# A change to a kernel

A Trainium2 kernel in raw Bass. Each change is traced through the code before it is run; then its result is given, and at the end why.

## The inputs

From the reference program:

~~~python
kernel_name = 'mk_adj_resnorm_d1_adj_r2_368dfd'
_drawn_inputs = setup_inputs
def setup_inputs(seed: int=0):
    np.random.seed(seed)
    _w = jnp.asarray
    def _rec_inputs():
        import jax
        import jax.numpy as jnp
        _gk = jax.random.key(seed)
        x = -0.0005963 + 1.001 * jax.random.normal(jax.random.fold_in(_gk, 1), (2048, 256), jnp.float32)
        _a = jax.random.bernoulli(jax.random.fold_in(_gk, 2), 0.0078125, (2048, 2048))
        _a = jnp.logical_or(_a, jnp.swapaxes(_a, -1, -2))
        _a = jnp.logical_or(_a, jnp.eye(2048, dtype=bool))
        _af = _a.astype(jnp.float32)
        adj = _af
        return (x, adj)
    x, adj = _rec_inputs()
    def _L0_gnn_setup():
        import jax, jax.numpy as jnp
        import numpy as np
        N = 3072
        D_IN = 256
        D_OUT = 256
        DENSITY = 0.005
        key = jax.random.key(seed)
        ks = jax.random.split(key, 12)
        x = jax.random.normal(ks[0], (N, D_IN), dtype=jnp.float32)
        adj_a = (jax.random.uniform(ks[1], (N, N)) < DENSITY).astype(jnp.float32)
        adj_b = (jax.random.uniform(ks[2], (N, N)) < DENSITY).astype(jnp.float32)
        W_sa = jax.random.normal(ks[3], (D_IN, D_OUT), dtype=jnp.float32) * (1.414 / np.sqrt(D_IN + D_OUT))
        a_sa = jax.random.normal(ks[4], (1, 2 * D_OUT), dtype=jnp.float32) * (1.414 / np.sqrt(1 + 2 * D_OUT))
        stdv = 1.0 / np.sqrt(D_OUT)
        W_gcnb = jax.random.uniform(ks[5], (D_IN, D_OUT), minval=-stdv, maxval=stdv, dtype=jnp.float32)
        b_gcnb = jax.random.uniform(ks[6], (D_OUT,), minval=-stdv, maxval=stdv, dtype=jnp.float32)
        s = 1.0 / np.sqrt(2 * D_IN)
        Wa = jax.random.uniform(ks[7], (1, 2 * D_IN), minval=-s, maxval=s, dtype=jnp.float32)
        ba = jax.random.uniform(ks[8], (1,), minval=-s, maxval=s, dtype=jnp.float32)
        Wb = jax.random.uniform(ks[9], (1, 2 * D_IN), minval=-s, maxval=s, dtype=jnp.float32)
        bb = jax.random.uniform(ks[10], (1,), minval=-s, maxval=s, dtype=jnp.float32)
        return {'x': x, 'adj_a': adj_a, 'adj_b': adj_b, 'W_sa': W_sa, 'a_sa': a_sa, 'W_gcnb': W_gcnb, 'b_gcnb': b_gcnb, 'Wa': Wa, 'ba': ba, 'Wb': Wb, 'bb': bb}
    _L0_gnn_all = _L0_gnn_setup()
    _L0_gnn_in = {k: v for k, v in _L0_gnn_all.items() if k in ('W_sa', 'a_sa', 'W_gcnb', 'b_gcnb', 'Wa', 'ba', 'Wb', 'bb')}
    del _L0_gnn_all
    return {'x': x, 'adj': adj, 'L0_gnn_W_sa': _L0_gnn_in['W_sa'], 'L0_gnn_a_sa': _L0_gnn_in['a_sa'], 'L0_gnn_W_gcnb': _L0_gnn_in['W_gcnb'], 'L0_gnn_b_gcnb': _L0_gnn_in['b_gcnb'], 'L0_gnn_Wa': _L0_gnn_in['Wa'], 'L0_gnn_ba': _L0_gnn_in['ba'], 'L0_gnn_Wb': _L0_gnn_in['Wb'], 'L0_gnn_bb': _L0_gnn_in['bb']}
def setup_inputs(seed=0):
    import zlib
    import numpy as np
    out = dict(_drawn_inputs(seed))
    spreads = {}
    factors = {'L0_gnn_a_sa': 5.401, 'L0_gnn_b_gcnb': 8.0, 'L0_gnn_Wa': 4.394}
    for name, (base, spread) in spreads.items():
        noise = np.random.default_rng([zlib.crc32(name.encode()), seed]).standard_normal(out[name].shape)
        drawn = base * np.exp(spread * noise) if base else spread * noise
        out[name] = jnp.asarray(drawn.astype(out[name].dtype))
    for name, factor in factors.items():
        out[name] = (out[name] * factor).astype(out[name].dtype)
    return out
~~~

## The kernel

This version passes the check below. Parts that the changes do not touch are left out, as marked.

~~~python
from contextlib import ExitStack
import math
import concourse.bass as bass
from concourse import mybir
F32 = mybir.dt.float32
F16 = mybir.dt.float16
BF16 = mybir.dt.bfloat16
ALU = mybir.AluOpType
ACT = mybir.ActivationFunctionType
AX = mybir.AxisListType
MAXABS = bass.bass_isa.ReduceOp.absmax
MAX = bass.bass_isa.ReduceOp.max
P = 128
N = 2048
D = 256
KT = D // P
JT = N // P
IB = 512
NB = N // IB
IT = IB // P
GJ = 4
NG = JT // GJ
RC = 2 * D + 4
HC = D + 1
G0 = D + 2
GC = D + 2
ST = 8
SF = 8
# ... lines 29 to 39 stand in the diff
FSHIFT = 14 * math.log(2.0)
XTOP = 2.0 ** 14
RDOWN = 2.0 ** -21
TINY = 1e-30
UNSCALE = 1.0 / (XTOP * XTOP * RDOWN)
def graph_layer(nc, xT, xrows, adjT, w_rhs, w_small, w_saT, a_cols, b_row, gate_bias, expo, out):
    with ExitStack() as ctx:
        def sb(name, shape, dt):
            return ctx.enter_context(nc.sbuf_tensor(name, shape, dt))
        def psum(name):
            return ctx.enter_context(nc.psum_tensor(name, [P, 512], F32))
        def sem(name):
            return ctx.enter_context(nc.semaphore(name))
        x_t = sb("x_t", [P, KT, N], F32)
        x_parts = sb("x_parts", [P, 2, KT * N], F16)
        x_hi, x_lo = x_parts[:, 0, :], x_parts[:, 1, :]
        w_f = sb("w_f", [P, KT, 2 * D], F32)
        w_hi = sb("w_hi", [P, KT, 2 * D], F16)
        w_lo = sb("w_lo", [P, KT, 2 * D], F16)
# ... lines 59 to 81 stand in the diff
        nsr = sb("nsr", [P, JT], F32)
        nsr_top = sb("nsr_top", [P, 1], F32)
        shift = sb("shift", [P, 1], F32)
        expo_b = sb("expo_b", [P, JT], F32)
# ... lines 86 to 92 left out
        bg = sb("bg", [P, D], F32)
        halfpow = sb("halfpow", [P, IT], F32)
        u_f = sb("u_f", [P, JT, 2], F32)
        sl_wide = sb("sl_wide", [P, N], F32)
        adj = sb("adj", [P, NB * JT * IB], F16)
        f_32 = sb("f_32", [P, SF, IB], F32)
        f_hi = sb("f_hi", [P, ST, IB], F16)
        f_lo = sb("f_lo", [P, ST, IB], F16)
# ... lines 101 to 108 left out
        gcn_s = late[:, IT * (D + GC):IT * (D + 2 * GC)].rearrange("p (t d) -> p t d", t=IT)
# ... lines 110 to 125 left out
        rstd = sb("rstd", [P, IT], F32)
        nmr = sb("nmr", [P, IT], F32)
        att = [psum(f"att{i}") for i in range(IT)]
        gcn = [psum(f"gcn{i}") for i in range(IT)]
# ... lines 130 to 156 stand in the diff
        expo_set = sem("expo_set")
        q_done = sem("q_done")
        wh_done = sem("wh_done")
        w_split = sem("w_split")
        xh_done = sem("xh_done")
        xl_done = sem("xl_done")
        r_done = sem("r_done")
        rh_done = sem("rh_done")
        rl_done = sem("rl_done")
# ... lines 166 to 169 left out
        fh_done = sem("fh_done")
        fl_done = sem("fl_done")
        gcn_sums = sem("gcn_sums")
        sums_done = sem("sums_done")
        unit_used = sem("unit_used")
        att_out = sem("att_out")
        gcn_out = sem("gcn_out")
# ... lines 177 to 185 left out
        half_added = sem("half_added")
        mixb_done = sem("mixb_done")
        res_done = sem("res_done")
        stats_done = sem("stats_done")
# ... lines 190 to 203 stand in the diff
            return r[:, t, 0:2 * G0].rearrange("p (h d) -> p h d", h=2)[:, :, 0:D]
        def wait_sums(eng, b, it):
            if it == IT - 1 and not (isinstance(b, int) and b == NB - 1):
                eng.wait_ge(unit_used, b * JT + JT)
            else:
# ... lines 209 to 225 stand in the diff
                sp.dma_start(out[:, bass.ds(b * IT, IT), :],
                             x_r[:, bass.ds(b * IT, IT), :]).then_inc(stored, 16)
            for m in range(JT - IT, JT):
                if m < JT - 1:
                    sp.wait_ge(res_out, m + 1)
                else:
                    sp.wait_ge(last_out, 1)
                sp.dma_start(out[:, m, :], x_r[:, m, :]).then_inc(stored, 16)
            sp.wait_ge(stored, (NB - 1 + IT) * 16)
        @block.gpsimd
        def _(pool):
            def load_adj(n):
                pool.dma_start(adj[:, n * GJ * IB:(n + 1) * GJ * IB],
                               adjT[:, n * GJ * IB:(n + 1) * GJ * IB]).then_inc(adj_dma[n % 4], 16)
# ... lines 240 to 254 stand in the diff
            nc.gpsimd.partition_all_reduce(shift[:], nsr_top[:], P, MAX).then_inc(shift_done, 1)
            load_adj(2)
            load_adj(3)
            for n in range(4, NB * NG):
                load_adj(n)
                landed(n - 3)
            for n in range(NB * NG - 3, NB * NG):
                landed(n)
            pool.wait_ge(rows_loaded, 16)
            for g in range(NB):
                rows = slice(g * IT, (g + 1) * IT)
                nc.gpsimd.tensor_scalar(x_r[:, rows, :], x_r[:, rows, :], 0.5, None, ALU.add).then_inc(half_added, 1)
            pool.wait_ge(misc_loaded, 16 * 3)
            with pool.Fori(0, NB - 1) as b:
# ... lines 269 to 275 left out
        def _(act):
            def exp_f(b, jt):
                nc.scalar.activation(f_32[:, jt % SF, :], sl_wide[:, bass.ds(b * IB, IB)], ACT.Exp,
                                     bias=expo_b[:, jt:jt + 1], scale=-(1.0 - LEAK)).then_inc(exp_done, 1)
            def cast_f(p, jt):
                act.wait_ge(f32_done, 2 * p + 2)
                if not isinstance(p, int) or 2 * p >= ST:
                    act.wait_ge(unit_used, 2 * p - ST + 2)
                nc.scalar.copy(f_hi[:, jt % ST:jt % ST + 2, :], f_32[:, jt % SF:jt % SF + 2, :])\
                  .then_inc(fh_done, 1)
            def pair(p, b, jt):
                exp_f(b, jt)
# ... lines 288 to 320 stand in the diff
                if t == S6_AFTER + 2:
# ... lines 322 to 328 stand in the diff
                if t in CAST_AT:
                    cast_f(CAST_AT.index(t), 2 * CAST_AT.index(t))
            for p in range(PRE, JT // 2):
                pair(p, 0, 2 * p)
            def sums_copy(b):
                for it in range(IT):
                    wait_sums(act, b, it)
                    nc.scalar.copy(gcn_s[:, it, :], gcn[it][:, 0:GC]).then_inc(gcn_out, 1)
                    nc.scalar.copy(att_s[:, it, 0:HC], att[it][:, 0:HC]).then_inc(att_out, 1)
            def normalise(b):
                act.wait_ge(norm_set, b + 1)
                for it in range(IT):
                    nc.scalar.activation(x_r[:, bass.ds(b * IT + it, 1), :], res[:, it, :], ACT.Identity,
                                         scale=rstd[:, it:it + 1], bias=nmr[:, it:it + 1]).then_inc(res_out, 1)
            def tanh_gates(b):
                act.wait_ge(z_set, b + 1)
                nc.scalar.activation(th_z[:], z[:], ACT.Tanh, scale=0.5).then_inc(thz_done, 1)
            def gated_gcn(b, it, gates):
                act.wait_ge(mixa_done, b * IT + it + 1)
                act.wait_ge(gate_set, gates)
                nc.scalar.activation(mix_b[:, it, :], mix_a[:, it, :], ACT.Copy,
                                     scale=gate[:, it, 1:2]).then_inc(mixb_done, 1)
# ... lines 351 to 357 stand in the diff
                    if h == 2:
                        sums_copy(b - 1)
                    if h == 3:
                        tanh_gates(b - 1)
# ... lines 362 to 367 left out
            with act.Fori(1, NB - 1) as b:
# ... lines 369 to 371 left out
            cast_f(NB * JT // 2 - 1, JT - 2)
            normalise(NB - 2)
            def gate_tanh(it):
                act.wait_ge(z_set, NB + it)
                nc.scalar.activation(th_z[:, it, :], z[:, it, :], ACT.Tanh, scale=0.5).then_inc(thz_done, 1)
            def tile_normalise(it):
                act.wait_ge(norm_set, NB + it)
                nc.scalar.activation(x_r[:, (NB - 1) * IT + it, :], res[:, it, :], ACT.Identity,
                                     scale=rstd[:, it:it + 1], bias=nmr[:, it:it + 1]).then_inc(res_out, 1)
# ... lines 381 to 394 left out
        def _(dve):
            chain = [0]
            def link(ins):
                chain[0] += 1
                ins.then_inc(dve_step, 1)
                dve.wait_ge(dve_step, chain[0])
            def masked_f(n, b, jt):
                dve.wait_ge(exp_done, n + 1)
                nc.vector.scalar_tensor_tensor(
                    out=f_32[:, jt % SF, :], in0=f_32[:, jt % SF, :], scalar=cap[:, jt:jt + 1],
                    in1=adj[:, bass.ds((b * JT + jt) * IB, IB)],
                    op0=ALU.min, op1=ALU.mult).then_inc(f32_done, 1)
            def low_part(p, jt):
                dve.wait_ge(fh_done, p + 1)
                if not isinstance(p, int) or 2 * p >= ST:
                    dve.wait_ge(unit_used, 2 * p - ST + 2)
                nc.vector.tensor_tensor(f_lo[:, jt % ST:jt % ST + 2, :], f_32[:, jt % SF:jt % SF + 2, :],
                                        f_hi[:, jt % ST:jt % ST + 2, :], ALU.subtract).then_inc(fl_done, 1)
            def masks(p, b, jt):
                if jt % GJ == 0:
                    dve.wait_ge(adj_ready, b * NG + jt // GJ + 1)
                masked_f(2 * p, b, jt)
                masked_f(2 * p + 1, b, jt + 1)
            def pair(p, b, jt):
                if not isinstance(p, int) or p >= PRE + 2:
                    low_part(p - 2, (jt - 4) % JT)
                masks(p, b, jt)
# ... lines 422 to 489 stand in the diff
                link(nc.vector.tensor_copy(r_hi[:, :, G0 + D:G0 + D + 2], u_f[:]))
                nc.vector.tensor_tensor(r_lo[:, :, G0 + D:G0 + D + 2], u_f[:], r_hi[:, :, G0 + D:G0 + D + 2],
                                        ALU.subtract).then_inc(r_cols, 1)
                dve.wait_ge(misc_loaded, 16 * 3)
                for c in range(2):
                    nc.vector.tensor_scalar(zc[:, :, c], s6[:, :, 2 + c], zbias[:, c:c + 1], None, ALU.add)
            def exponents():
                dve.wait_ge(shift_done, 1)
                nc.vector.tensor_scalar(expo_q[:], shift[:], -FSHIFT, None, ALU.add)
                nc.vector.tensor_scalar(expo_c[:], nsr[:], shift[:], FSHIFT, ALU.subtract, ALU.add)
                nc.vector.tensor_scalar(expo_b[:], s6[:, :, 5], -1.0, None, ALU.mult).then_inc(dve_step, 1)
                chain[0] += 1
# ... lines 502 to 508 stand in the diff
                    out=halves(r_lo, t), in0=r_bank(t), scalar=down(t),
                    in1=halves(r_hi, t), op0=ALU.mult, op1=ALU.subtract).then_inc(rl_done, 1)
                if t == S6_AFTER:
                    small_columns()
                if t == S6_AFTER + 1:
                    exponents()
                if t == S6_AFTER + 2:
                    dve.wait_ge(cap_done, 1)
                if t in MASK_AT:
                    masks(MASK_AT.index(t), 0, 2 * MASK_AT.index(t))
                if t in LOW_AT:
                    low_part(LOW_AT.index(t), 2 * LOW_AT.index(t))
            dve.wait_ge(q_done, 1)
            nc.vector.tensor_scalar(q_un[:], q[:], unscale[:], None, ALU.mult)
            for p in range(PRE, JT // 2):
                pair(p, 0, 2 * p)
            base = chain[0]
            LINKS = 7
            def block_link(b, k, ins):
                ins.then_inc(dve_step, 1)
# ... lines 529 to 535 stand in the diff
                block_link(b, 0, nc.vector.tensor_tensor(den[:], att_s[:, :, D], q[:, bass.ds(b * IT, IT)],
                                                         ALU.mult))
                block_link(b, 1, nc.vector.tensor_scalar(den[:], den[:], EPS_SUM, None, ALU.add))
                block_link(b, 2, nc.vector.reciprocal(rden[:], den[:]))
                block_link(b, 3, nc.vector.tensor_tensor(alpha[:], rden[:], q_un[:, bass.ds(b * IT, IT)],
                                                         ALU.mult))
            def gates_out(b):
                dve.wait_ge(thz_done, b + 1)
                nc.vector.tensor_scalar(gate[:], th_z[:], 0.5, 0.5, ALU.mult, ALU.add).then_inc(gate_set, 1)
                dve.wait_ge(gate_set, b + 1)
                block_link(b, 4, nc.vector.tensor_tensor(alpha2[:], alpha[:], gate[:, :, 0], ALU.mult))
            def gcn_message(it, gcn_in):
                nc.vector.scalar_tensor_tensor(out=mix_a[:, it, :], in0=gcn_in, scalar=unscale[:], in1=bg[:],
                                               op0=ALU.mult, op1=ALU.add).then_inc(mixa_done, 1)
            def mix_att(b, it, att_in):
                dve.wait_ge(mixb_done, b * IT + it + 1)
                nc.vector.scalar_tensor_tensor(out=mix_c[:, it, :], in0=att_in, scalar=alpha2[:, it:it + 1],
                                               in1=mix_b[:, it, :], op0=ALU.mult,
# ... lines 554 to 561 left out
            def variance(b):
# ... lines 563 to 569 left out
                nc.vector.scalar_tensor_tensor(out=var_eps[:], in0=diff2[:], scalar=0.25, in1=var_in[:],
                                               op0=ALU.mult, op1=ALU.add).then_inc(var_set, 1)
            def norm_bias(b):
                dve.wait_ge(rstd_done, b + 1)
                nc.vector.scalar_tensor_tensor(out=nmr[:], in0=mean[:], scalar=-1.0, in1=rstd[:], op0=ALU.mult,
                                               op1=ALU.mult).then_inc(norm_set, 1)
            dve.wait_ge(half_added, NB)
            def block_steps(b):
                for h in range(JT // 2):
# ... lines 579 to 585 left out
                    if h == 5:
                        for it in range(IT):
                            mix_att(b - 1, it, att_s[:, it, 0:D])
# ... lines 589 to 592 left out
            with dve.Fori(1, NB - 1) as b:
# ... lines 594 to 597 left out
            low_part(NB * JT // 2 - 2, JT - 4)
            low_part(NB * JT // 2 - 1, JT - 2)
            chain[0] = base + (NB - 1) * LINKS
            def mark(ins):
                chain[0] += 1
                ins.then_inc(dve_step, 1)
# ... lines 604 to 610 stand in the diff
                gate_input(it)
                gcn_message(it, gcn[it][:, 0:D])
            def gates_of(it):
                dve.wait_ge(thz_done, NB + it)
                nc.vector.tensor_scalar(gate[:, it, :], th_z[:, it, :], 0.5, 0.5, ALU.mult,
                                        ALU.add).then_inc(gate_set, 1)
            def tile_steps(it):
                m, one = (NB - 1) * IT + it, slice(it, it + 1)
                wait_sums(dve, NB - 1, it)
                den_set = mark(nc.vector.tensor_scalar(den[:, one], att[it][:, D:D + 1], q[:, m:m + 1], EPS_SUM,
                                                       ALU.mult, ALU.add))
# ... lines 622 to 624 left out
                rden_set = mark(nc.vector.reciprocal(rden[:, one], den[:, one]))
                dve.wait_ge(dve_step, rden_set)
                alpha_set = mark(nc.vector.tensor_scalar(alpha2[:, one], rden[:, one], q_un[:, m:m + 1],
                                                         gate[:, it, 0:1], ALU.mult, ALU.mult))
                dve.wait_ge(dve_step, alpha_set)
                mix_att(NB - 1, it, att[it][:, 0:D])
# ... lines 631 to 640 left out
            def tile_norm_bias(it):
                one = slice(it, it + 1)
                dve.wait_ge(rstd_done, NB + it)
                nc.vector.scalar_tensor_tensor(out=nmr[:, one], in0=mv[:, it, 0:1], scalar=-1.0,
                                               in1=rstd[:, one], op0=ALU.mult, op1=ALU.mult)\
                  .then_inc(norm_set, 1)
            def normalise_last():
                it = IT - 1
                dve.wait_ge(rstd_done, NB + it)
                nc.vector.tensor_scalar(x_r[:, JT - 1, :], res[:, it, :], mv[:, it, 0:1], rstd[:, it:it + 1],
                                        ALU.subtract, ALU.mult).then_inc(last_out, 1)
# ... lines 652 to 660 left out
        def _(pe):
            pe.wait_ge(v_loaded, 16 * 3)
            for k in range(KT):
                for dk in range(KT):
# ... lines 665 to 677 stand in the diff
                        pe.wait_ge(w_split, k + 1)
                    xs = slice(k * N + t * P, k * N + (t + 1) * P)
                    for i, (xx, ww) in enumerate(((x_hi, w_hi), (x_hi, w_lo), (x_lo, w_hi))):
                        ins = nc.tensor.matmul(out_ap, xx[:, xs], ww[:, k, :],
                                               start=(k == 0 and i == 0), stop=(k == KT - 1 and i == 2))
                return ins
            def small_products(m):
                for k in range(KT):
                    xs = slice(k * N + m * P, k * N + (m + 1) * P)
                    nc.tensor.matmul(gcn[1][:, 12 * m:12 * m + 12], x_hi[:, xs], w6_parts[:, k, :],
                                     start=(k == 0), stop=False, skip_group_check=True)
                    ins = nc.tensor.matmul(gcn[1][:, 12 * m:12 * m + 6], x_lo[:, xs], w6_parts[:, k, 0:6],
                                           start=False, stop=(k == KT - 1), skip_group_check=True)
                return ins
# ... lines 692 to 709 stand in the diff
            def adj_part(b, jt, it):
                a = adj[:, bass.ds((b * JT + jt) * IB + it * P, P)]
                if jt == 0:
                    pe.wait_ge(gcn_out, b * IT + it + 1)
                nc.tensor.matmul(gcn[it][:, 0:GC], a, r_hi[:, jt, G0:RC], start=(jt == 0), stop=False,
                                 skip_group_check=True)
                return nc.tensor.matmul(gcn[it][:, 0:GC], a, r_lo[:, jt, G0:RC], start=False,
                                        stop=(jt == JT - 1), skip_group_check=True)
            def high_part(b, jt, it):
                f = f_hi[:, jt % ST, it * P:(it + 1) * P]
                if jt == 0:
                    pe.wait_ge(rl_done, JT - IT + it + 1)
                    pe.wait_ge(att_out, b * IT + it + 1)
                nc.tensor.matmul(att[it][:, 0:HC], f, r_hi[:, jt, 0:HC], start=(jt == 0), stop=False,
                                 skip_group_check=True)
                nc.tensor.matmul(att[it][:, 0:D], f, r_lo[:, jt, 0:D], start=False, stop=False,
                                 skip_group_check=True)
            def low_part(b, jt, it):
                ins = nc.tensor.matmul(att[it][:, 0:HC], f_lo[:, jt % ST, it * P:(it + 1) * P],
                                       r_hi[:, jt, 0:HC], start=False, stop=(jt == JT - 1),
                                       skip_group_check=True)
                if jt == JT - 1 and (it < IT - 1 or b is last):
                    ins.then_inc(sums_done, 1)
                return ins
            def unit(b, jt):
                pe.wait_ge(rl_done, max(jt + 1, JT - IT))
                if jt % GJ == 0:
                    pe.wait_ge(adj_ready, b * NG + jt // GJ + 1)
                if jt in (0, JT - 1):
                    for it in range(IT):
                        adj_part(b, jt, it)
                        if it == 0:
                            pe.wait_ge(fh_done, b * (JT // 2) + jt // 2 + 1)
                            pe.wait_ge(fl_done, b * (JT // 2) + jt // 2 + 1)
                        high_part(b, jt, it)
                        ins = low_part(b, jt, it)
                else:
                    for it in range(IT):
                        adj_part(b, jt, it)
                    pe.wait_ge(fh_done, b * (JT // 2) + jt // 2 + 1)
                    for it in range(IT):
                        high_part(b, jt, it)
                    pe.wait_ge(fl_done, b * (JT // 2) + jt // 2 + 1)
# ... lines 753 to 759 stand in the diff
                unit(last, jt).then_inc(unit_used, 1)
            pe.wait_ge(adj_ready, NB * NG)
            def tail_adj(it):
                for jt in range(JT - TAIL, JT):
                    ins = adj_part(last, jt, it)
                ins.then_inc(gcn_sums, 1)
            tail_adj(0)
            for it in range(IT):
# ... lines 768 to 771 left out
                for jt in range(JT - TAIL, JT):
                    if it == 0:
                        pe.wait_ge(fh_done, (last * JT + jt) // 2 + 1)
                    high_part(last, jt, it)
                    if it == 0:
                        pe.wait_ge(fl_done, (last * JT + jt) // 2 + 1)
                    low_part(last, jt, it)
# ... lines 779 to 809 left out
~~~

## The check

Each version is built for the chip and then run in the instruction-level simulator with its race detector on. The run must end, and the outputs must be finite and agree with the reference within bounds. A version can fail by a data race, a semaphore race, a deadlock, NaN or inf, wrong values, a read of memory that it has not written, or a refusal by the build. The simulator fills memory that was never written with NaN and refuses most reads of bytes that still belong to an earlier tile. The race detector takes semaphore waits and drains, with what follows from them, as order. Queue order serves between TensorE's matmuls and transposes, except in the row-tile case below; on another engine it does not order a compute instruction's write after an earlier compute instruction's read, whatever the distance. It also counts as data races, when nothing orders them, two engines on one PSUM bank and 32-partition quadrant, reads included; two matmuls from different row tiles of one tiling mode into one bank and quadrant; and two Pool instructions in which different Q7 cores both read or both write the same 16 partitions, the cores being counted from each operand's start partition. A wait on an engine's compute instruction covers its earlier compute instructions. Most reads of SBUF or PSUM bytes last written under another tensor's name are refused, padding included.

## Change 1, to the kernel above

~~~diff
--- before.py
+++ after.py
@@ -29,11 +29,15 @@
 LEAK = 0.01
 EPS_SUM = 1e-5
 EPS_VAR = 1e-5
-S6_AFTER = 3
-EXP_AT = (5, 8)
-MASK_AT = (6, 9)
-CAST_AT = (8, 11)
-LOW_AT = (10, 13)
+CUT = (0, 3, 7, 11, 16)
+NC = len(CUT) - 1
+S6_AFTER = 6
+ROW_AFTER = 8
+EXP_AT = (14, 15)
+MASK_AT = (14, 15)
+CAST_AT = ()
+LOW_AT = ()
+LEAD = 8
 PRE = len(EXP_AT)
 TAIL = 7
 GCN_BESIDE = {0: 2, 2: 3}
@@ -59,23 +63,21 @@
         w6 = sb("w6", [P, KT, 6], F32)
         wsat = sb("wsat", [P, KT, D], F32)
         acols = sb("acols", [P, KT, 2], F32)
-        ones = sb("ones", [P, P], F32)
-        vl_wide = sb("vl_wide", [P, KT, P], F32)
-        peaks_x = sb("peaks_x", [P, NB], F32)
-        peak_x = sb("peak_x", [P, 2], F32)
+        ident = sb("ident", [P, P], F32)
+        sl_cols = sb("sl_cols", [P, JT], F32)
+        sl_rows = sb("sl_rows", [JT, P], F32)
+        peaks_x = sb("peaks_x", [P, NC], F32)
         peaks_w = sb("peaks_w", [P, 2], F32)
-        peak_w = sb("peak_w", [P, 2], F32)
-        top_x = sb("top_x", [P, 2], F32)
+        top_x = sb("top_x", [P, NC + 1], F32)
         top_w = sb("top_w", [P, 2], F32)
-        inv_x = sb("inv_x", [P, 2], F32)
-        inv_w = sb("inv_w", [P, 2], F32)
-        scale_x = sb("scale_x", [P, 2], F32)
-        r_first = sb("r_first", [P, 1], F32)
+        scale_x = sb("scale_x", [P, NC + 1], F32)
+        r_down = sb("r_down", [P, NC], F32)
         scale_w = sb("scale_w", [P, 2], F32)
         w6_parts = sb("w6_parts", [P, KT, 12], F16)
         w6_hi, w6_lo = w6_parts[:, :, 0:6], w6_parts[:, :, 6:12]
-        unscale6 = sb("unscale6", [P, 2], F32)
+        unscale6 = sb("unscale6", [P, NC], F32)
         unscale = sb("unscale", [P, 1], F32)
+        unscale_z = sb("unscale_z", [P, 1], F32)
         rscale = sb("rscale", [P, 1], F32)
         s6_low = sb("s6_low", [P, JT, 6], F32)
         s6 = sb("s6", [P, JT, 6], F32)
@@ -130,27 +132,31 @@
         v_loaded = sem("v_loaded")
         w_loaded = sem("w_loaded")
         misc_loaded = sem("misc_loaded")
-        x_loaded = [sem(f"x_loaded{c}") for c in range(NB)]
-        peak_parts = sem("peak_parts")
+        x_loaded = [sem(f"x_loaded{c}") for c in range(NC)]
+        sl_stored = sem("sl_stored")
+        sl_ready = [sem(f"sl_ready{i}") for i in range(2)]
+        sl_picked = sem("sl_picked")
+        sl_turned = sem("sl_turned")
+        sl_in_rows = sem("sl_in_rows")
+        ident_set = sem("ident_set")
         rows_loaded = sem("rows_loaded")
         adj_dma = [sem(f"adj_dma{i}") for i in range(4)]
         adj_ready = sem("adj_ready")
-        ones_set = sem("ones_set")
         v_done = sem("v_done")
         v_copied = sem("v_copied")
-        vl_set = sem("vl_set")
         s6_done = sem("s6_done")
         s6_copied = sem("s6_copied")
-        sl_done = sem("sl_done")
-        sl_copied = sem("sl_copied")
         peak_w_done = sem("peak_w_done")
+        peak_6_done = sem("peak_6_done")
         peak_x_done = sem("peak_x_done")
         top_w_done = sem("top_w_done")
+        top_6_done = sem("top_6_done")
         top_x_done = sem("top_x_done")
         dve_step = sem("dve_step")
         scale_w_set = sem("scale_w_set")
         scale_x_set = sem("scale_x_set")
-        r_first_set = sem("r_first_set")
+        r_down_set = sem("r_down_set")
+        scale_6_set = sem("scale_6_set")
         w6_split = sem("w6_split")
         nsr_top_done = sem("nsr_top_done")
         shift_done = sem("shift_done")
@@ -190,14 +196,17 @@
         res_out = sem("res_out")
         last_out = sem("last_out")
         stored = sem("stored")
+        sl_dram = nc.dram_tensor("sl_dram", (JT, P), F32, kind="Internal").ap()
         block = ctx.enter_context(nc.Block())
         x_hi3 = x_hi.rearrange("p (k i) -> p k i", k=KT)
         x_lo3 = x_lo.rearrange("p (k i) -> p k i", k=KT)
         r_banks = [*att, *gcn[2:]]
-        def chunk_scale(c):
-            return scale_x[:, min(c, 1):min(c, 1) + 1]
+        def chunk(t):
+            return sum(t >= cut for cut in CUT[1:-1])
+        def cols(c):
+            return slice(CUT[c] * P, CUT[c + 1] * P)
         def down(t):
-            return r_first[:] if t < IT else RDOWN
+            return r_down[:, chunk(t):chunk(t) + 1]
         def r_bank(t):
             return r_banks[t % len(r_banks)][:].rearrange("p (h d) -> p h d", h=2)
         def halves(r, t):
@@ -209,17 +218,19 @@
                 eng.wait_ge(sums_done, b * (IT - 1) + it + 1)
         @block.sync
         def _(sp):
-            sp.dma_start(wsat[:], w_saT).then_inc(v_loaded, 16)
-            sp.dma_start(acols[:], a_cols).then_inc(v_loaded, 16)
-            sp.dma_start(w6[:, :, 0:4], w_small).then_inc(v_loaded, 16)
-            for c in range(NB):
-                if c == NB - 1:
-                    sp.dma_start(w_f[:], w_rhs).then_inc(w_loaded, 16)
-                sp.dma_start(x_t[:, :, c * IB:(c + 1) * IB], xT[:, :, c * IB:(c + 1) * IB]).then_inc(x_loaded[c], 16)
+            for c in range(NC):
+                sp.dma_start(x_t[:, :, cols(c)], xT[:, :, cols(c)]).then_inc(x_loaded[c], 16)
             sp.dma_start(zbias[:], gate_bias.partition_broadcast(P)).then_inc(misc_loaded, 16)
             sp.dma_start(bg[:], b_row.partition_broadcast(P)).then_inc(misc_loaded, 16)
             sp.dma_start(halfpow[:], expo.partition_broadcast(P)).then_inc(misc_loaded, 16)
-            sp.wait_ge(adj_ready, NG)
+            sp.wait_ge(sl_in_rows, 1)
+            sp.dma_start(sl_dram, sl_rows[:]).then_inc(sl_stored, 16)
+            sp.wait_ge(sl_stored, 16)
+            for half, tiles in enumerate((slice(0, IT), slice(IT, JT))):
+                sp.dma_start(sl_wide[:, tiles.start * P:tiles.stop * P],
+                             sl_dram[tiles, :].rearrange("t p -> (t p)").partition_broadcast(P))\
+                  .then_inc(sl_ready[half], 16)
+            sp.wait_ge(adj_ready, 2 * NG)
             sp.dma_start(x_r[:], xrows).then_inc(rows_loaded, 16)
             with sp.Fori(0, NB - 1) as b:
                 sp.wait_ge(res_out, b * IT + IT)
@@ -240,15 +251,23 @@
             def landed(n):
                 pool.wait_ge(adj_dma[n % 4], 16 * (n // 4 + 1))
                 pool.sem_inc(adj_ready, 1)
-            def top_of_x(g):
-                pool.wait_ge(peak_x_done, g + 1)
-                nc.gpsimd.partition_all_reduce(top_x[:, g:g + 1], peak_x[:, g:g + 1], P,
+            def top_of_x(c):
+                pool.wait_ge(peak_x_done, c + 1)
+                nc.gpsimd.partition_all_reduce(top_x[:, c:c + 1], peaks_x[:, c:c + 1], P,
                                                MAXABS).then_inc(top_x_done, 1)
+            nc.gpsimd.memset(ident[:], 1.0).then_inc(ident_set, 1)
+            pool.wait_ge(ident_set, 1)
+            nc.gpsimd.affine_select(ident[:], ident[:], [[-1, P]], ALU.is_equal, 0.0, base=0,
+                                    channel_multiplier=1).then_inc(ident_set, 1)
+            pool.wait_ge(peak_w_done, 1)
+            nc.gpsimd.partition_all_reduce(top_w[:, 0:1], peaks_w[:, 0:1], P, MAXABS).then_inc(top_w_done, 1)
             top_of_x(0)
-            pool.wait_ge(peak_w_done, 1)
-            nc.gpsimd.partition_all_reduce(top_w[:], peak_w[:], P, MAXABS).then_inc(top_w_done, 1)
+            load_adj(0)
             top_of_x(1)
-            load_adj(0)
+            pool.wait_ge(peak_6_done, 1)
+            nc.gpsimd.partition_all_reduce(top_w[:, 1:2], peaks_w[:, 1:2], P, MAXABS).then_inc(top_6_done, 1)
+            top_of_x(2)
+            top_of_x(3)
             load_adj(1)
             landed(0)
             pool.wait_ge(nsr_top_done, 1)
@@ -288,33 +307,25 @@
                 exp_f(b, jt + 1)
                 if not isinstance(p, int) or p > PRE:
                     cast_f(p - 1, (jt - 2) % JT)
-            def sl_copy(c):
-                act.wait_ge(sl_done, c + 1)
-                nc.scalar.copy(sl_wide[:, c * IB:(c + 1) * IB], att[c][:]).then_inc(sl_copied, 1)
             def x_high(c):
-                act.wait_ge(scale_x_set, min(c, 1) + 1)
-                nc.scalar.activation(x_hi3[:, :, c * IB:(c + 1) * IB], x_t[:, :, c * IB:(c + 1) * IB], ACT.Copy,
-                                     scale=chunk_scale(c)).then_inc(xh_done, 1)
-            act.wait_ge(v_done, 1)
-            nc.scalar.copy(w6[:, :, 4:6], gcn[0][:, 0:2 * KT].rearrange("p (k c) -> p k c", k=KT))\
-              .then_inc(v_copied, 1)
-            act.wait_ge(ones_set, 1)
-            act.wait_ge(v_copied, 1)
-            for k in range(KT):
-                nc.scalar.activation(vl_wide[:, k, :], ones[:], ACT.Copy, scale=w6[:, k, 4:5]).then_inc(vl_set, 1)
-            x_high(0)
-            sl_copy(0)
+                act.wait_ge(scale_x_set, c + 1)
+                nc.scalar.activation(x_hi3[:, :, cols(c)], x_t[:, :, cols(c)], ACT.Copy,
+                                     scale=scale_x[:, c:c + 1]).then_inc(xh_done, 1)
+            act.dma_start(w_f[:], w_rhs).then_inc(w_loaded, 16)
+            act.dma_start(wsat[:], w_saT).then_inc(v_loaded, 16)
+            act.dma_start(acols[:], a_cols).then_inc(v_loaded, 16)
+            act.dma_start(w6[:, :, 0:4], w_small).then_inc(v_loaded, 16)
             act.wait_ge(scale_w_set, 1)
             for k in range(KT):
                 nc.scalar.activation(w_hi[:, k, :], w_f[:, k, :], ACT.Copy,
                                      scale=scale_w[:, 0:1]).then_inc(wh_done, 1)
-            sl_copy(1)
-            x_high(1)
-            x_high(2)
-            sl_copy(2)
-            x_high(3)
-            sl_copy(3)
-            act.wait_ge(r_first_set, 1)
+            x_high(0)
+            act.wait_ge(v_done, 1)
+            nc.scalar.copy(w6[:, :, 4:6], gcn[0][:, 0:2 * KT].rearrange("p (k c) -> p k c", k=KT))\
+              .then_inc(v_copied, 1)
+            for c in range(1, NC):
+                x_high(c)
+            act.wait_ge(r_down_set, 1)
             for t in range(JT):
                 act.wait_ge(r_done, t + 1)
                 nc.scalar.activation(halves(r_hi, t), r_bank(t), ACT.Copy, scale=down(t)).then_inc(rh_done, 1)
@@ -322,7 +333,11 @@
                     act.wait_ge(expo_set, 1)
                     nc.scalar.activation(q[:], s6[:, :, 4], ACT.Exp, bias=expo_q[:], scale=-LEAK).then_inc(q_done, 1)
                     nc.scalar.activation(cap[:], expo_c[:], ACT.Exp).then_inc(cap_done, 1)
-                    act.wait_ge(sl_copied, NB)
+                if t == ROW_AFTER:
+                    act.wait_ge(sl_turned, 1)
+                    nc.scalar.copy(sl_rows[:], gcn[0][0:JT, 0:P]).then_inc(sl_in_rows, 1)
+                if t == EXP_AT[0]:
+                    act.wait_ge(sl_ready[0], 16)
                 if t in EXP_AT:
                     exp_f(0, 2 * EXP_AT.index(t))
                     exp_f(0, 2 * EXP_AT.index(t) + 1)
@@ -351,7 +366,7 @@
             def tanh_mix(b, it):
                 act.wait_ge(mixc_done, b * IT + it + 1)
                 nc.scalar.activation(th[:, it, :], mix_c[:, it, :], ACT.Tanh, scale=0.5).then_inc(th_done, 1)
-            act.wait_ge(misc_loaded, 16 * 3)
+            act.wait_ge(sl_ready[1], 16)
             def block_steps(b):
                 for h in range(JT // 2):
                     pair(b * (JT // 2) + h, b, 2 * h)
@@ -422,68 +437,73 @@
             def x_low(c):
                 dve.wait_ge(xh_done, c + 1)
                 nc.vector.scalar_tensor_tensor(
-                    out=x_lo3[:, :, c * IB:(c + 1) * IB], in0=x_t[:, :, c * IB:(c + 1) * IB],
-                    scalar=chunk_scale(c), in1=x_hi3[:, :, c * IB:(c + 1) * IB],
-                    op0=ALU.mult, op1=ALU.subtract).then_inc(xl_done, 1)
-            nc.vector.memset(ones[:], 1.0).then_inc(ones_set, 1)
+                    out=x_lo3[:, :, cols(c)], in0=x_t[:, :, cols(c)], scalar=scale_x[:, c:c + 1],
+                    in1=x_hi3[:, :, cols(c)], op0=ALU.mult, op1=ALU.subtract).then_inc(xl_done, 1)
             nc.vector.memset(r_hi[:, :, D:D + 2], 1.0).then_inc(r_cols, 1)
             def peak_of_x(c):
                 dve.wait_ge(x_loaded[c], 16)
-                nc.vector.tensor_reduce(peaks_x[:, c:c + 1], x_t[:, :, c * IB:(c + 1) * IB], AX.XY, ALU.max,
-                                        apply_absolute_value=True).then_inc(peak_parts, 1)
-            def scale_of_x(g):
-                dve.wait_ge(top_x_done, g + 1)
-                link(nc.vector.reciprocal(inv_x[:, g:g + 1], top_x[:, g:g + 1]))
-                nc.vector.tensor_scalar(scale_x[:, g:g + 1], inv_x[:, g:g + 1], XTOP, None,
-                                        ALU.mult).then_inc(scale_x_set, 1)
-            peak_of_x(0)
-            dve.wait_ge(peak_parts, 1)
-            nc.vector.tensor_scalar(peak_x[:, 0:1], peaks_x[:, 0:1], TINY, None, ALU.max).then_inc(peak_x_done, 1)
-            dve.wait_ge(v_copied, 1)
-            nc.vector.tensor_reduce(peaks_w[:, 1:2], w6[:], AX.XY, ALU.max, apply_absolute_value=True)
-            peak_of_x(1)
-            scale_of_x(0)
-            peak_of_x(2)
-            dve.wait_ge(w_loaded, 16)
-            link(nc.vector.tensor_reduce(peaks_w[:, 0:1], w_f[:], AX.XY, ALU.max, apply_absolute_value=True))
-            nc.vector.tensor_tensor(peak_w[:, 0:1], peaks_w[:, 0:1], peaks_w[:, 1:2], ALU.max)
-            nc.vector.tensor_scalar(peak_w[:, 1:2], peaks_w[:, 1:2], TINY, None, ALU.max).then_inc(peak_w_done, 1)
-            peak_of_x(3)
-            dve.wait_ge(peak_parts, NB)
-            link(nc.vector.tensor_reduce(peaks_x[:, 0:1], peaks_x[:], AX.X, ALU.max))
-            nc.vector.tensor_scalar(peak_x[:, 1:2], peaks_x[:, 0:1], TINY, None, ALU.max).then_inc(peak_x_done, 1)
-            dve.wait_ge(top_w_done, 1)
-            link(nc.vector.tensor_scalar(top_w[:, 0:1], top_w[:, 0:1], TINY, None, ALU.max))
-            link(nc.vector.reciprocal(inv_w[:], top_w[:]))
-            nc.vector.tensor_scalar(scale_w[:], inv_w[:], XTOP, None, ALU.mult).then_inc(scale_w_set, 1)
-            x_low(0)
-            scale_of_x(1)
-            nc.vector.tensor_scalar(r_first[:], top_x[:, 0:1], inv_x[:, 1:2], RDOWN, ALU.mult,
-                                    ALU.mult).then_inc(r_first_set, 1)
-            for k in range(KT):
+                nc.vector.tensor_reduce(peaks_x[:, c:c + 1], x_t[:, :, cols(c)], AX.XY, ALU.max,
+                                        apply_absolute_value=True).then_inc(peak_x_done, 1)
+            def scale_of(scale, top):
+                link(nc.vector.reciprocal(scale, top))
+                return nc.vector.tensor_scalar(scale, scale, XTOP, XTOP / TINY, ALU.mult, ALU.min)
+            def scale_of_x(c):
+                dve.wait_ge(top_x_done, c + 1)
+                scale_of(scale_x[:, c:c + 1], top_x[:, c:c + 1]).then_inc(scale_x_set, 1)
+            def w_low(k):
                 dve.wait_ge(wh_done, k + 1)
                 nc.vector.scalar_tensor_tensor(out=w_lo[:, k, :], in0=w_f[:, k, :], scalar=scale_w[:, 0:1],
                                                in1=w_hi[:, k, :], op0=ALU.mult,
                                                op1=ALU.subtract).then_inc(w_split, 1)
-            dve.wait_ge(scale_w_set, 1)
+            dve.wait_ge(w_loaded, 16)
+            nc.vector.tensor_reduce(peaks_w[:, 0:1], w_f[:], AX.XY, ALU.max,
+                                    apply_absolute_value=True).then_inc(peak_w_done, 1)
+            peak_of_x(0)
+            dve.wait_ge(top_w_done, 1)
+            scale_of(scale_w[:, 0:1], top_w[:, 0:1]).then_inc(scale_w_set, 1)
+            scale_of_x(0)
+            w_low(0)
+            w_low(1)
+            x_low(0)
+            peak_of_x(1)
+            dve.wait_ge(v_loaded, 16 * 3)
+            dve.wait_ge(v_copied, 1)
+            nc.vector.tensor_reduce(peaks_w[:, 1:2], w6[:], AX.XY, ALU.max,
+                                    apply_absolute_value=True).then_inc(peak_6_done, 1)
+            scale_of_x(1)
+            peak_of_x(2)
+            x_low(1)
+            scale_of_x(2)
+            peak_of_x(3)
+            dve.wait_ge(top_6_done, 1)
+            scale_of(scale_w[:, 1:2], top_w[:, 1:2]).then_inc(scale_6_set, 1)
+            x_low(2)
+            scale_of_x(3)
+            link(nc.vector.tensor_reduce(top_x[:, NC:NC + 1], top_x[:, 0:NC], AX.X, ALU.max))
+            link(scale_of(scale_x[:, NC:NC + 1], top_x[:, NC:NC + 1]))
+            nc.vector.tensor_scalar(r_down[:], top_x[:, 0:NC], scale_x[:, NC:NC + 1], RDOWN / XTOP, ALU.mult,
+                                    ALU.mult).then_inc(r_down_set, 1)
+            dve.wait_ge(scale_6_set, 1)
             link(nc.vector.tensor_scalar(w6_hi, w6[:], scale_w[:, 1:2], None, ALU.mult))
             nc.vector.scalar_tensor_tensor(out=w6_lo, in0=w6[:], scalar=scale_w[:, 1:2], in1=w6_hi,
                                            op0=ALU.mult, op1=ALU.subtract).then_inc(w6_split, 1)
-            nc.vector.tensor_scalar(unscale[:], top_x[:, 1:2], top_w[:, 0:1], UNSCALE, ALU.mult, ALU.mult)
-            nc.vector.tensor_scalar(unscale6[:], top_x[:], top_w[:, 1:2], 1.0 / (XTOP * XTOP), ALU.mult, ALU.mult)
-            dve.wait_ge(scale_x_set, 2)
-            link(nc.vector.tensor_scalar(rscale[:], scale_x[:, 1:2], scale_w[:, 0:1], RDOWN, ALU.mult, ALU.mult))
-            for c in range(1, NB):
-                x_low(c)
+            x_low(3)
+            nc.vector.tensor_scalar(unscale[:], top_x[:, NC:NC + 1], top_w[:, 0:1], UNSCALE, ALU.mult, ALU.mult)
+            nc.vector.tensor_scalar(unscale_z[:], top_x[:, NC:NC + 1], top_w[:, 1:2], UNSCALE, ALU.mult, ALU.mult)
+            nc.vector.tensor_scalar(unscale6[:], top_x[:, 0:NC], top_w[:, 1:2], 1.0 / (XTOP * XTOP), ALU.mult,
+                                    ALU.mult)
+            link(nc.vector.tensor_scalar(rscale[:], scale_x[:, NC:NC + 1], scale_w[:, 1:2], RDOWN, ALU.mult, ALU.mult))
             def small_columns():
                 dve.wait_ge(s6_done, 1)
                 products = gcn[1][:, 0:JT * 12].rearrange("p (t c) -> p t c", t=JT)
                 link(nc.vector.tensor_copy(s6_low[:], products[:, :, 6:12]))
                 link(nc.vector.tensor_tensor(s6[:], products[:, :, 0:6], s6_low[:], ALU.add))
-                for g, tiles in enumerate((slice(0, IT), slice(IT, JT))):
-                    nc.vector.tensor_scalar(s6[:, tiles, :], s6[:, tiles, :], unscale6[:, g:g + 1], None,
+                for c in range(NC):
+                    tiles = slice(CUT[c], CUT[c + 1])
+                    nc.vector.tensor_scalar(s6[:, tiles, :], s6[:, tiles, :], unscale6[:, c:c + 1], None,
                                             ALU.mult).then_inc(s6_copied, 1)
-                dve.wait_ge(s6_copied, 2)
+                dve.wait_ge(s6_copied, NC)
+                nc.vector.tensor_copy(sl_cols[:], s6[:, :, 4]).then_inc(sl_picked, 1)
                 link(nc.vector.tensor_scalar(nsr[:], s6[:, :, 5], -LEAK, None, ALU.mult))
                 nc.vector.tensor_reduce(nsr_top[:], nsr[:], AX.X, ALU.max).then_inc(nsr_top_done, 1)
                 link(nc.vector.tensor_scalar(u_f[:], s6[:, :, 0:2], rscale[:], None, ALU.mult))
@@ -502,7 +522,6 @@
                 dve.wait_ge(dve_step, chain[0])
                 nc.vector.tensor_scalar(expo_b[:], expo_b[:], shift[:], FSHIFT, ALU.subtract, ALU.add)\
                   .then_inc(expo_set, 1)
-            dve.wait_ge(sl_copied, 1)
             for t in range(JT):
                 dve.wait_ge(rh_done, t + 1)
                 nc.vector.scalar_tensor_tensor(
@@ -529,7 +548,7 @@
                 dve.wait_ge(dve_step, base + b * LINKS + k + 1)
             def gates_in(b):
                 dve.wait_ge(gcn_out, (b + 1) * IT + IT)
-                nc.vector.scalar_tensor_tensor(out=z[:], in0=gcn_s[:, :, D:D + 2], scalar=unscale[:],
+                nc.vector.scalar_tensor_tensor(out=z[:], in0=gcn_s[:, :, D:D + 2], scalar=unscale_z[:],
                                                in1=zc[:, bass.ds(b * IT, IT), :], op0=ALU.mult,
                                                op1=ALU.add).then_inc(z_set, 1)
                 dve.wait_ge(att_out, (b + 1) * IT + IT)
@@ -604,7 +623,7 @@
                 return chain[0]
             def gate_input(it):
                 dve.wait_ge(gcn_sums, it + 1)
-                nc.vector.scalar_tensor_tensor(out=z[:, it, :], in0=gcn[it][:, D:D + 2], scalar=unscale[:],
+                nc.vector.scalar_tensor_tensor(out=z[:, it, :], in0=gcn[it][:, D:D + 2], scalar=unscale_z[:],
                                                in1=zc[:, (NB - 1) * IT + it, :], op0=ALU.mult,
                                                op1=ALU.add).then_inc(z_set, 1)
             def gcn_of(it):
@@ -665,13 +684,6 @@
                     ins = nc.tensor.matmul(gcn[0][:, 2 * k:2 * k + 2], wsat[:, dk, k * P:(k + 1) * P],
                                            acols[:, dk, :], start=(dk == 0), stop=(dk == KT - 1))
             ins.then_inc(v_done, 1)
-            pe.wait_ge(vl_set, KT)
-            for c in range(NB):
-                pe.wait_ge(x_loaded[c], 16)
-                for k in range(KT):
-                    ins = nc.tensor.matmul(att[c][:], vl_wide[:, k, :], x_t[:, k, c * IB:(c + 1) * IB],
-                                           start=(k == 0), stop=(k == KT - 1))
-                ins.then_inc(sl_done, 1)
             def x_products(out_ap, t):
                 for k in range(KT):
                     if t == 0:
@@ -692,18 +704,25 @@
             for t in range(JT):
                 if t >= len(r_banks):
                     pe.wait_ge(rl_done, t - len(r_banks) + 1)
-                elif t < NB:
-                    pe.wait_ge(sl_copied, t + 1)
-                pe.wait_ge(xl_done, t // IT + 1)
+                if t == 0:
+                    pe.wait_ge(xh_done, 1)
+                if t in CUT:
+                    pe.wait_ge(xl_done, chunk(t) + 1)
                 x_products(r_banks[t % len(r_banks)][:], t).then_inc(r_done, 1)
                 if t == S6_AFTER:
                     pe.wait_ge(w6_split, 1)
-                    pe.wait_ge(xl_done, NB)
+                    pe.wait_ge(xl_done, NC)
                     for m in range(JT):
                         ins = small_products(m)
                     ins.then_inc(s6_done, 1)
+                if t == ROW_AFTER:
+                    pe.wait_ge(ident_set, 2)
+                    pe.wait_ge(v_copied, 1)
+                    pe.wait_ge(sl_picked, 1)
+                    nc.tensor.transpose(gcn[0][0:JT, 0:P], sl_cols[:], ident[:]).then_inc(sl_turned, 1)
             pe.wait_ge(r_cols, 2)
-            pe.wait_ge(s6_copied, 2)
+            pe.wait_ge(s6_copied, NC)
+            pe.wait_ge(sl_in_rows, 1)
             pe.sem_inc(gcn_out, IT)
             pe.sem_inc(att_out, IT)
             last = NB - 1
@@ -753,7 +772,28 @@
                     for it in range(IT):
                         ins = low_part(b, jt, it)
                 return ins
-            with pe.Fori(0, NB - 1) as b:
+            for jt in range(LEAD):
+                pe.wait_ge(rl_done, jt + 1)
+                if jt % GJ == 0:
+                    pe.wait_ge(adj_ready, jt // GJ + 1)
+                for it in range(IT):
+                    adj_part(0, jt, it)
+            for jt in range(JT):
+                pe.wait_ge(fh_done, jt // 2 + 1)
+                for it in range(IT):
+                    high_part(0, jt, it)
+                pe.wait_ge(fl_done, jt // 2 + 1)
+                for it in range(IT):
+                    ins = low_part(0, jt, it)
+                ins.then_inc(unit_used, 1)
+                ahead = jt + LEAD
+                if ahead < JT:
+                    pe.wait_ge(rl_done, ahead + 1)
+                    if ahead % GJ == 0:
+                        pe.wait_ge(adj_ready, ahead // GJ + 1)
+                    for it in range(IT):
+                        adj_part(0, ahead, it)
+            with pe.Fori(1, NB - 1) as b:
                 for jt in range(JT):
                     unit(b, jt).then_inc(unit_used, 1)
             for jt in range(JT - TAIL):
~~~

### Trace

1. Hunks in order.
- Constants: `CUT = (0, 3, 7, 11, 16)`, `NC` 4, `S6_AFTER` 6, `ROW_AFTER` 8, `EXP_AT` and `MASK_AT` (14, 15), `CAST_AT` and `LOW_AT` empty, `LEAD = 8`; `PRE` stays 2.
- Buffers: `ones`, `vl_wide`, `peak_*`, `inv_*` go; `ident`, `sl_cols`, `sl_rows`, `r_down`, `unscale_z` come.
- Semaphores: `sl_*`, `ident_set`, `peak_6_done`, `top_6_done`, `scale_6_set`, `r_down_set` come.
- Helpers: `sl_dram`, `chunk`, `cols`, `down`.
- SP: loads x by chunk, then sends `sl_rows` through DRAM into `sl_wide`.
- Pool: builds `ident`, reduces per chunk.
- ACT: issues the weight loads, splits x, copies `sl_rows` from `gcn[0]`, waits on `sl_ready`.
- DVE: per-chunk scales, `sl_cols`, `unscale_z`.
- PE: the broadcast matmuls go, a transpose into `gcn[0]` comes, and block 0 is written out with `adj_part` running `LEAD` tiles ahead.

2. Start-up scales. Can the engines lock here? DVE's `peak_w_done` needs only `w_loaded`; Pool answers with `top_w_done`, then `top_of_x(0)`. DVE sets `scale_w_set` and the first `scale_x_set`. ACT then runs both `wh_done` copies, `x_high(0)`, and the `v_copied` copy. DVE's `w_low`, `x_low(0)`, `peak_of_x(1)` and `peak_6_done` follow, and Pool goes on to `top_of_x(2)` and `top_of_x(3)`. Each wait has an earlier supplier, so this closes. In `scale_of`, the reciprocal is linked by `dve_step` before the in-place `tensor_scalar`. `top_x[:, NC:NC + 1]` is linked before `scale_of` reads it, and `scale_x[:, NC:NC + 1]` before `r_down` reads it.

3. The `sl` path. DVE writes `sl_cols` after `dve.wait_ge(s6_copied, NC)` and increments `sl_picked`. PE waits for `ident_set` 2, `v_copied` 1 and `sl_picked` 1, then writes `gcn[0][0:JT, 0:P]`; `v_copied` orders it after ACT's earlier read of that bank. ACT copies the result after `sl_turned`, and SP stores it after `sl_in_rows`. SP waits for `sl_stored` 16 before reading `sl_dram`. ACT waits for `sl_ready[0]` at t = 14 before `exp_f`, and for `sl_ready[1]` before later blocks. The DMA completion waits are the full 16 that the Trainium skill's DMA page requires. Closed. At t = 8 DVE's wait on `cap_done` is met by ACT at t = 8, after DVE's `exponents` at t = 7.

4. PSUM ownership of the r banks. `r_banks = [*att, *gcn[2:]]` has six entries. t = 4 and t = 10 use index 4, which is `gcn[2]`; t = 5 and t = 11 use index 5, `gcn[3]`. t = 12 to 15 use `att[0]` to `att[3]`. For t ≥ 6, PE waits for `rl_done` t − 5, so the largest such wait, at t = 15, is 10. It covers DVE's reads for t = 0 to 9 only.

5. The first accumulation after the loop. The old `unit` had `pe.wait_ge(rl_done, max(jt + 1, JT - IT))`, which is 12 at jt = 0 and covers t = 10 and t = 11. The new lead loop has `pe.wait_ge(rl_done, jt + 1)`, which is 1 at jt = 0. Does anything else order `adj_part(0, 0, 2)` into `gcn[2]` after the t = 10 reads?
- `r_cols` 2 and `s6_copied` 4 come from DVE's `small_columns` at t = 6.
- `sl_in_rows` comes from ACT at t = 8.
- `adj_ready` 1 is Pool's `landed(0)`, which precedes Pool's wait for `nsr_top_done`.
- `gcn_out` is raised by PE itself: `pe.sem_inc(gcn_out, IT)`.

None follows DVE's t = 10 instruction, whose `in0=r_bank(t)` reads `gcn[2]` and which makes `rl_done` 11. ACT's t = 10 read, which makes `rh_done` 11, is not covered either. So PE's matmul on `gcn[2]` is unordered with two other engines' reads of the same bank and quadrants. `gcn[3]` is the same with t = 11. Later lead trips wait only up to 8, after the write. The printed instructions leave no order; the Trainium skill's PSUM page says the chip neither stalls nor arbitrates there, and the check counts this as a data race.

6. The `att` banks in block 0. `high_part` at jt = 0 keeps `pe.wait_ge(rl_done, JT - IT + it + 1)`, so 13, 14, 15, 16 for `att[0]` to `att[3]`, which t = 12 to 15 filled. These are safe. `gcn[0]` is protected by `sl_in_rows`, and `gcn[1]` by `s6_copied`.

7. The empty `CAST_AT` and `LOW_AT`. Who now issues `cast_f(0)`, `cast_f(1)`, `low_part(0)` and `low_part(1)`? ACT's `pair` runs for p = 2 to 7, with `p > PRE` guarding `cast_f(p - 1, ...)`: at p = 3 it casts pair 2. DVE's `pair` has `p >= PRE + 2`: at p = 4 it makes low part 2. `if t in CAST_AT` and `if t in LOW_AT` never hold. Pairs 0 and 1 therefore get neither cast nor low part, so `f_hi` slots 0 to 3 are not written for them.

8. Following the counts. ACT's casts of pairs 2 and 3 raise `fh_done` to 1 and 2. At p = 5 `cast_f(4, 8)` waits for `unit_used` ≥ 2·4 − 8 + 2 = 2. DVE's `low_part(2, 4)` waits for `fh_done` ≥ 3, which only that cast can supply. PE at jt = 0 passes `fh_done` ≥ 1, reads `f_hi` slot 0, which nobody wrote, then waits for `fl_done` ≥ 1 before any `unit_used`. DVE waits on ACT, ACT on PE, PE on DVE: a cycle, preceded by a read of unwritten memory. Both are certain too, but both come after the lead loop in PE's order.

9. Remaining places. `unscale_z` matches columns `D:D + 2`, which `rscale` now scales with `scale_w[:, 1:2]`, and `r_down` replaces `r_first` per chunk. The removed waits on `sl_copied` and `ones_set` went with their producers. The added tensors are small beside the removed ones, so no space sum is needed.

10. Weighing. Three faults stand. The unordered write to `gcn[2]` comes in PE's first lead trip and rests on no timing: no wait covers DVE's and ACT's t = 10 reads. The unwritten `f_hi` read and the ring of waits come later in PE's program. A detector that goes by semaphore order should meet the bank race first. Forecast: a data race on `gcn[2]` or `gcn[3]` between the lead `adj_part` and the r-bank reads.

Verdict before the run: it fails with a data race (chance of passing: 2 in 100).

### Result

The version failed with a data race.

~~~text
PsumBankConflict: PSUM bank conflict (core 0): PE WRITE(gcn2) and the earlier Activation READ(gcn2) both use PSUM bank 6, partitions 0-31, and nothing orders them: the earlier instruction is Activation instruction #25 and engine PE is only synchronized with Activation instructions through #24.
Prior Instruction I-232 : ACT Activation wait:S[r_done]>=11 out=[dt.float16@r_hi_set+5160:[[8256, 128], [258, 2], [1, 256]]] in=[dt.float32@gcn2_set:[[512, 128], [1, 512]], 0, dt.float32@r_down_set+2:[[4, 128], [1, 1]], 0] func=ActivationFunctionType.Copy  update:S[rh_done]++1
Current Instruction I-1607 :  PE Matmult wait:S[gcn_out]>=3 out=[dt.float32@gcn2_set:[[512, 128], [1, 258]]] in=[dt.float16@r_hi_set+258:[[8256, 128], [1, 258]], dt.float16@adj_set+256:[[32768, 128], [1, 128]]] start_tensor_calc=True stop_tensor_calc=False tile_size=(128, 128) tile_position=(0, 0) 
~~~

## Trying a fix

Step 5 found it: the write to `gcn2`, bank 6, by instruction I-1607 is the lead loop's `adj_part(0, 0, 2)`, and Activation's unordered read, waiting for `r_done` 11, is t = 10. Steps 7 and 8 name the hidden faults, mended by filling `CAST_AT` and `LOW_AT`.

~~~diff
--- before.py
+++ after.py
@@ -36,6 +36,6 @@
 EXP_AT = (14, 15)
 MASK_AT = (14, 15)
-CAST_AT = ()
-LOW_AT = ()
+CAST_AT = (14, 15)
+LOW_AT = (14, 15)
 LEAD = 8
 PRE = len(EXP_AT)
@@ -774,5 +774,5 @@
                 return ins
             for jt in range(LEAD):
-                pe.wait_ge(rl_done, jt + 1)
+                pe.wait_ge(rl_done, max(jt + 1, JT - IT))
                 if jt % GJ == 0:
                     pe.wait_ge(adj_ready, jt // GJ + 1)
~~~

`rl_done` 12 follows DVE's reads at t = 10 and 11, and these follow ACT's, so both banks are free. Pairs 0 and 1 regain their casts and low parts. At t = 14 and 15 ACT's cast needs DVE's masks, which precede DVE's low part, so no ring forms. The remaining risk is a fault later in block 0 or in left-out lines; a pass is likely. Chance of passing: 86 in 100.

The patched version passed the check.

The pass confirms that nothing races, locks or reads unwritten bytes with all three edits in; it was not run on a chip. The wait cures the race, and the two tuples restore the missing pairs, though no run tested either part alone. Since the wait stands before all four tiles, the lead's matmuls into `gcn[0]` and `gcn[1]` also wait for `rl_done` 12; before tiles 2 and 3 alone would be narrower.

## Why change 1 failed

The deciding rule is in the check: two engines on one PSUM bank and quadrant with nothing ordering them are a data race, reads included. Before the change, `unit`'s `max(jt + 1, JT - IT)`, 12 at jt = 0, protected these banks. By the Trainium skill's PSUM page, colliding reads mostly get wrong data, so a run on the chip can go wrong when the two overlap (not run).

The trace in hindsight. The forecast was right: step 5, with step 4's arithmetic, decided it.

Step 8 is false in "DVE waits on ACT, ACT on PE, PE on DVE". `cast_f(4, 8)` first waits for `f32_done` ≥ 2·4 + 2 = 10. The masks of pairs 0 to 3 give 8, and `masks(4, ...)` stands behind `low_part(2, 4)`, which waits for `fh_done` ≥ 3. ACT and DVE therefore lock each other without PE. The ring is thus not in PE's program, where steps 8 and 10 place it; PE would only wait behind it at `fl_done` ≥ 1.

The missing casts and low parts of pairs 0 and 1 are real in the code, but the run stopped at the race before showing them; the patched version supplies them. Step 9's "small beside the removed ones" is too strong: `ident` and `sl_rows` take 512 bytes per partition each, against 1,536 for `ones` and `vl_wide` together, though the total still falls.

To carry over. When an accumulation is moved out of a guarded routine into a loop that runs ahead, carry over the wait that freed its PSUM banks, or another order that does the same, and recompute for each bank the last earlier access by another engine and the count that covers it.
